# A change to a kernel

A Trainium2 kernel in Tile for eight cores. Each change is traced through the code before it is run; then its result is given, and at the end why.

## The inputs

From the reference program:

~~~python
kernel_name = 'mk_sandwich_d2_jaxref_r8_bdbc2e'
~~~

The reference program's inputs, by name, type and shape, before any split over the cores:

~~~text
L0_attn_hidden_states: bfloat16 [16, 256, 128]
L0_attn_Wq: bfloat16 [128, 128]
L0_attn_bq: bfloat16 [128]
L0_attn_Wk: bfloat16 [128, 128]
L0_attn_bk: bfloat16 [128]
L0_attn_Wv: bfloat16 [128, 128]
L0_attn_bv: bfloat16 [128]
L0_attn_Wo: bfloat16 [128, 128]
L0_attn_bo: bfloat16 [128]
L0_attn_ln_w: bfloat16 [128]
L0_attn_ln_b: bfloat16 [128]
L0_ffn_shared_w1: bfloat16 [512, 128]
L0_ffn_shared_w2: bfloat16 [128, 512]
L0_ffn_experts_w1: bfloat16 [8, 512, 128]
L0_ffn_experts_w2: bfloat16 [8, 128, 512]
L0_ffn_gate_w: bfloat16 [8, 128]
L1_attn_w_v: bfloat16 [128, 128]
L1_attn_b_v: bfloat16 [128]
L1_attn_w_wqk: bfloat16 [128, 256]
L1_attn_b_wqk: bfloat16 [256]
L1_attn_w_qk: bfloat16 [128, 256]
L1_attn_b_qk: bfloat16 [256]
L1_attn_w_out: bfloat16 [128, 128]
L1_attn_b_out: bfloat16 [128]
L1_attn_w_pos_embedding: bfloat16 [127]
L1_attn_pos_embedding: bfloat16 [511]
L1_ffn_Wr: bfloat16 [128, 16]
L1_ffn_Wg: bfloat16 [16, 128, 64]
L1_ffn_Wu: bfloat16 [16, 128, 64]
L1_ffn_Wd: bfloat16 [16, 64, 128]
L1_ffn_Sg: bfloat16 [128, 128]
L1_ffn_Su: bfloat16 [128, 128]
L1_ffn_Sd: bfloat16 [128, 128]
~~~

## The kernel

This version passes the check below.

~~~python
from itertools import zip_longest
import numpy as np
import concourse.bass as bass
import concourse.tile as tile
from concourse import mybir
F32 = mybir.dt.float32
BF = mybir.dt.bfloat16
ACT = mybir.ActivationFunctionType
OP = mybir.AluOpType
AX = mybir.AxisListType
PSUM = bass.MemoryType.PSUM
EPS = 1e-5
NB = 2
S = 256
D = 128
NH = 16
HD = 8
def input_shard_spec():
    eight = ("core_a", "core_b", "hbm")
    return {
        "L0_attn_hidden_states": (eight, None, None),
        "L0_ffn_experts_w1": (eight, None, None),
        "L0_ffn_experts_w2": (eight, None, None),
    }
def const_table():
    p = np.arange(128)
    bf = np.zeros((128, 384), np.float32)
    bf[p, p] = 1.0
    bf[0, 128:256] = 1.0
    bf[p, 256 + 127 - p] = 1.0
    words = (bf.view(np.uint32) >> 16).astype(np.uint16).view(np.float32)
    rest = np.zeros((128, 8), np.float32)
    rest[p, (p // HD) % 4] = 1.0
    rest[:, 4:6] = -0.5
    rest[:, 6] = EPS
    rest[:, 7] = EPS * EPS
    return np.concatenate([words, rest], axis=1)
class Net:
    def __init__(self, tc, ins, outs):
        self.tc, self.nc, self.outs = tc, tc.nc, outs
        self.starting, self.sides, self.rest, self.stT, self.loT = [], [], [None] * NB, [None] * NB, [None] * NB
        self.xT, self.G, self.CT, self.qk1 = [None] * NB, [None] * NB, [None] * NB, [None] * NB
        self.fill_from, self.xs, self.shift, self.fill = 3, [None] * NB, [None] * NB, []
        self.ins = {k: v[tuple(slice(None) for _ in v.shape)] for k, v in ins.items()}
    def load(self, cp):
        nc, ins = self.nc, self.ins
        t = lambda shape, dt, name: cp.tile(shape, dt, name=name)
        sync, act, gp = nc.sync, nc.scalar, nc.gpsimd
        self.x_bf = t([128, NB, 2, D], BF, "x_bf")
        xin = ins["L0_attn_hidden_states"]
        sync.dma_start(out=self.x_bf[:, 0], in_=xin[0].rearrange("(p i) d -> p i d", i=2))
        self.wqkv = t([128, 3, D], BF, "wqkv")
        self.cst = t([128, 200], F32, "cst")
        act.dma_start(out=self.cst[:], in_=nc.inline_tensor(const_table(), name="const_table")[:, :])
        self.lnwb = t([128, 2], BF, "lnwb")
        self.bqkv = t([128, 3 * D], BF, "bqkv")
        nc.vector.memset(self.bqkv[:], 0.0)
        sync.dma_start(out=self.lnwb[:, 0:1], in_=ins["L0_attn_ln_w"].unsqueeze(1))
        sync.dma_start(out=self.lnwb[:, 1:2], in_=ins["L0_attn_ln_b"].unsqueeze(1))
        for i, n in enumerate(("Wq", "Wk", "Wv")):
            sync.dma_start(out=self.wqkv[:, i], in_=ins["L0_attn_" + n][:, :])
        gp.dma_start(out=self.x_bf[:, 1], in_=xin[1].rearrange("(p i) d -> p i d", i=2))
        for i, n in enumerate(("bq", "bk", "bv")):
            sync.dma_start(out=self.bqkv[0:1, i * D:(i + 1) * D], in_=ins["L0_attn_" + n].unsqueeze(0))
        cb = self.cst[:].bitcast(BF)
        self.ident, self.row0, self.flip = cb[:, 0:128], cb[:, 128:256], cb[:, 256:384]
        self.maskf = self.cst[:, 192:196]
        self.nhalf = self.cst[:, 196:198]
        self.epsc = self.cst[:, 198:200]
        self.selm = t([128, 4, S], BF, "selm")
        gp.tensor_copy(self.selm[:], self.maskf.unsqueeze(2).broadcast_to([128, 4, S]))
        self.v1 = []
        for layer in range(2):
            row = []
            for b in range(NB):
                v = t([128, 2, NH, HD + 1], BF, f"v1_{layer}_{b}")
                gp.memset(v[:], 1.0)
                row.append(v)
            self.v1.append(row)
        self.vlh = [t([128, 2, NH, 2, HD + 1], BF, f"vlh{b}") for b in range(NB)]
        self.Cpad = [t([128, 2, 128], BF, f"Cpad{b}") for b in range(NB)]
        self.lnwbf = t([128, 2], F32, "lnwbf")
        nc.vector.tensor_copy(self.lnwbf[:], self.lnwb[:])
        self.bo = t([128, D], BF, "bo")
        sync.dma_start(out=self.bo[:], in_=ins["L0_attn_bo"].partition_broadcast(128))
        self.wo = t([128, D], BF, "wo")
        sync.dma_start(out=self.wo[:], in_=ins["L0_attn_Wo"][:, :])
        self.w1n = t([128, 2, 4, D], BF, "w1n")
        self.w2n = t([128, 2, 512], BF, "w2n")
        sync.dma_start(out=self.w1n[:, 0], in_=ins["L0_ffn_experts_w1"][0].rearrange("(p c) d -> p c d", c=4))
        sync.dma_start(out=self.w2n[:, 0], in_=ins["L0_ffn_experts_w2"][0])
        sync.dma_start(out=self.w1n[:, 1], in_=ins["L0_ffn_shared_w1"].rearrange("(p c) d -> p c d", c=4))
        sync.dma_start(out=self.w2n[:, 1], in_=ins["L0_ffn_shared_w2"][:, :])
        self.gw = t([128, D], BF, "gw")
        gp.memset(self.gw[:], 0.0)
        sync.dma_start(out=self.gw[0:8, :], in_=ins["L0_ffn_gate_w"][:, :])
        for b in range(NB):
            gp.memset(self.vlh[b][:], 0.0)
            gp.memset(self.Cpad[b][:], 0.0)
        self.selc = t([128, 8, 128], BF, "selc")
        gp.tensor_copy(self.selc[:].rearrange("p c (a f) -> p (c a) f", a=2), self.ident[:, 0:16].unsqueeze(2).broadcast_to([128, 16, 64]))
        self.wv1 = t([128, D], BF, "wv1")
        sync.dma_start(out=self.wv1[:], in_=ins["L1_attn_w_v"][:, :])
        self.wwqk = t([128, 2 * D], BF, "wwqk")
        sync.dma_start(out=self.wwqk[:], in_=ins["L1_attn_w_wqk"][:, :])
        self.wgqk = t([128, 2 * D], BF, "wgqk")
        sync.dma_start(out=self.wgqk[:], in_=ins["L1_attn_w_qk"][:, :])
        self.wout = t([128, D], BF, "wout")
        sync.dma_start(out=self.wout[:], in_=ins["L1_attn_w_out"][:, :])
        self.b1v = t([128, D], BF, "b1v")
        sync.dma_start(out=self.b1v[:], in_=ins["L1_attn_b_v"].partition_broadcast(128))
        self.b1o = t([128, D], BF, "b1o")
        sync.dma_start(out=self.b1o[:], in_=ins["L1_attn_b_out"].partition_broadcast(128))
        bq4 = t([128, 8], BF, "bq4")
        sync.dma_start(out=bq4[:, 0:2], in_=ins["L1_attn_b_wqk"].rearrange("(i p) -> p i", p=128))
        sync.dma_start(out=bq4[:, 2:4], in_=ins["L1_attn_b_qk"].rearrange("(i p) -> p i", p=128))
        sync.dma_start(out=bq4[:, 4:6], in_=ins["L1_attn_pos_embedding"][0:256].rearrange("(i p) -> p i", p=128))
        for h in range(2):
            sync.dma_start(out=bq4[h * 64:(h + 1) * 64, 6:7], in_=ins["L1_attn_w_pos_embedding"][0:64].unsqueeze(1))
        self.bq4r = bq4
        self.bq4 = t([128, 4], F32, "bq4f")
        self.posb = t([128, 3], F32, "posb")
        self.wr = t([128, 16], BF, "wr")
        sync.dma_start(out=self.wr[:], in_=ins["L1_ffn_Wr"][:, :])
        self.wg = t([128, 18, 64], BF, "wg")
        self.wu = t([128, 18, 64], BF, "wu")
        self.wd = t([128, 9, D], BF, "wd")
        for w, n, s in ((self.wg, "Wg", "Sg"), (self.wu, "Wu", "Su")):
            sync.dma_start(out=w[:, 16:18].rearrange("p a f -> p (a f)"), in_=ins["L1_ffn_" + s][:, :])
            sync.dma_start(out=w[:, 0:16], in_=ins["L1_ffn_" + n].rearrange("e d f -> d e f"))
        sync.dma_start(out=self.wd[:, 8], in_=ins["L1_ffn_Sd"][:, :])
        for h in range(2):
            sync.dma_start(out=self.wd[h * 64:(h + 1) * 64, 0:8],
                           in_=ins["L1_ffn_Wd"].rearrange("(c two) f d -> two f c d", two=2)[h])
        self.wt = [t([128, 2, 4, 128], BF, f"wt{e}") for e in range(2)]
        self.wall = t([128, 8, 2, 4, 128], BF, "wall")
        self.gwt = t([128, 8], BF, "gwt")
        self.rz = t([128, NB, 4, 32], F32, "rz")
        self.x1 = [t([128, 2, D], F32, f"xres{b}") for b in range(NB)]
    def prep_small(self):
        nc = self.nc
        ps = self.pp.tile([128, 128], BF, name="prep_ps", tag="ps1")
        nc.tensor.transpose(ps[:], self.gw[:], self.ident)
        nc.vector.tensor_copy(self.gwt[:], ps[:, 0:8])
        pf = self.pp.tile([128, 4], F32, name="flip_ps", tag="ps1")
        nc.tensor.matmul(pf[:, 0:3], self.flip, self.bq4r[:, 4:7], start=True, stop=True)
        nc.vector.tensor_copy(self.bq4[:], self.bq4r[:, 0:4])
        nc.vector.tensor_copy(self.posb[:, 0:1], pf[:, 1:2])
        nc.vector.tensor_copy(self.posb[:, 1:2], pf[:, 0:1])
        nc.vector.tensor_copy(self.posb[:, 2:3], pf[:, 2:3])
    def prep_w(self, e):
        nc = self.nc
        for half in range(2):
            ps = self.pp.tile([128, 4, 128], BF, name="prepw_ps", tag="ps1")
            for c in range(4):
                src = self.w2n[:, e].rearrange("p (q c) -> p c q", c=4)[:, c] if half else self.w1n[:, e, c]
                nc.tensor.transpose(ps[:, c], src, self.ident)
            nc.vector.tensor_copy(self.wt[e][:, half], ps[:])
    def prepare(self):
        yield 1.8
        self.prep_w(0)
        self.spread()
        yield 1.8
        self.prep_w(1)
        yield 1.8
        self.prep_small()
    def spread(self):
        with self.tc.collective(replica_groups=[list(range(8))], shared_outs=[self.wall[:]], sems=1) as cc:
            (recv,) = cc.sems
            flat = lambda a: a.rearrange("p a c q -> p (a c q)")
            cc.remote_dma_broadcast_einops(self.wall[:].rearrange("p r a c q -> p r (a c q)"), flat(self.wt[0][:]), remote_sem=recv, repeat="R p f -> S p R f")
            cc.wait_inc(recv, 16, acquire=[self.wall[:]])
    def weights(self, e, half):
        return self.wt[1][:, half] if e == 8 else self.wall[:, e, half]
    def stats(self, y, n, tag):
        nc, wp = self.nc, self.wp
        st = wp.tile([128, n, 6], F32, name="bnst", tag=tag + "st")
        mv = wp.tile([128, n, 2], F32, name="bnmv", tag=tag + "mv")
        for i in range(n):
            nc.vector.bn_stats(st[:, i], y[:, i])
        for i in range(n):
            nc.vector.bn_aggr(mv[:, i], st[:, i])
        return mv
    def rstd(self, mv, tag):
        nc, wp = self.nc, self.wp
        rs = wp.tile([128, 2], F32, name="rs", tag=tag + "rs")
        ve = wp.tile([128, 2], F32, name="ve", tag=tag + "ve")
        nc.vector.tensor_scalar(ve[:], mv[:, :, 1], EPS, None, OP.add)
        nc.gpsimd.tensor_tensor(rs[:], ve[:], self.nhalf, OP.pow)
        return rs
    def add_ln(self, b, y, x_in):
        nc, wp = self.nc, self.wp
        mv = self.stats(y, 2, "a")
        rs = self.rstd(mv, "a")
        for i in range(2):
            nc.vector.scalar_tensor_tensor(self.x1[b][:, i], y[:, i], rs[:, i:i + 1], x_in[:, i], OP.mult, OP.add)
        if self.shift[b] is None:
            self.shift[b] = wp.tile([128, 2], F32, name=f"shift{b}", bufs=1)
            nc.gpsimd.tensor_tensor(self.shift[b][:], mv[:, :, 0], rs[:], OP.mult)
        else:
            sh = wp.tile([128, 2], F32, name="sh", tag="sh")
            nc.gpsimd.tensor_tensor(sh[:], mv[:, :, 0], rs[:], OP.mult)
            nc.gpsimd.tensor_tensor(self.shift[b][:], self.shift[b][:], sh[:], OP.add)
    def ln(self, b):
        nc, wp = self.nc, self.wp
        mv = self.stats(self.x1[b], 2, "b")
        return mv, self.rstd(mv, "b")
    def attend(self, b, qT, kz, v1, bias=None, before=None, lag=3):
        nc = self.nc
        av = None
        todo = []
        state = {"first": True}
        def weigh(n):
            for kt, gp, jp, ex in todo[:n]:
                for gg in range(2):
                    for jj in range(2):
                        h = 4 * (2 * gp + gg) + 2 * jp + jj
                        for qt in range(2):
                            nc.tensor.matmul(av[:, qt, h], ex[:, gg, jj, qt * 128:(qt + 1) * 128], v1[:, kt, h],
                                             start=state["first"], stop=True, skip_group_check=True)
                            state["first"] = False
            del todo[:n]
        for c in range(8):
            kt, gp, jp = c // 4, c % 2, (c // 2) % 2
            sim = self.bp.tile([128, 2, 2, S], F32, name="sim", tag="big")
            for jj in range(2):
                for gg in range(2):
                    g, j = 2 * gp + gg, 2 * jp + jj
                    r = slice(32 * g, 32 * g + 32)
                    nc.tensor.matmul(sim[:, gg, jj], kz[r, j, kt * 128:(kt + 1) * 128], qT[r, :], start=True, stop=True)
            ex = self.wp.tile([128, 2, 2, S], BF, name="ex", tag="ex", bufs=6)
            nc.scalar.activation(ex[:], sim[:], ACT.Exp, bias=0.0 if bias is None else bias[:, kt:kt + 1])
            todo.append((kt, gp, jp, ex))
            if before is not None and c in before:
                before[c]()
            if c % 2 and c >= lag:
                if av is None:
                    av = self.pp.tile([128, 2, NH, HD + 1], F32, name="av", tag=f"ps{b}")
                weigh(2)
            yield 0.904
        self.rest[b] = lambda: (weigh(len(todo)), av)[1]
    def tick(self, dt):
        for side in self.sides:
            side[0] -= dt
        while self.sides:
            side = min(self.sides, key=lambda s: s[0])
            if side[0] > 0:
                break
            self.advance(side)
    def advance(self, side):
        with self.tc.high_priority(offset=400):
            dt = next(side[1], None)
        if dt is None:
            self.sides.remove(side)
        else:
            side[0] += dt
    def launch(self, gen):
        self.starting.append([0, gen])
    def run(self, main):
        for dt in main:
            self.tick(dt)
        for side in self.starting:
            self.sides.append(side)
            self.advance(side)
        self.starting = []
    def until(self, ready):
        while not ready():
            self.tick(max(0, min(s[0] for s in self.sides)))
    def normalise(self, av, rz, out):
        nc = self.nc
        nc.vector.reciprocal(rz, av[:, :, :, HD])
        nc.vector.tensor_tensor(out, av[:, :, :, 0:HD], rz.unsqueeze(3).broadcast_to([128, 2, NH, HD]), OP.mult)
    def transpose2(self, b, src, dst):
        nc = self.nc
        ps = self.pp.tile([128, 2, 128], BF, name="tp", tag=f"ps{b}")
        for i in range(2):
            nc.tensor.transpose(ps[:, i], src[:, i], self.ident)
        nc.vector.tensor_copy(dst, ps[:].rearrange("p i q -> p (i q)"))
    def start(self):
        nc, wp = self.nc, self.wp
        T = 4
        x = self.x_bf[:].rearrange("p b i d -> p (b i) d")
        st = wp.tile([128, T, 6], F32, name="st0", bufs=1)
        mv = wp.tile([128, T, 2], F32, name="mv0", bufs=1)
        rs = wp.tile([128, 2, T], F32, name="rs0", bufs=1)
        sd = wp.tile([128, 2, T], F32, name="sd0", bufs=1)
        dummy = wp.tile([128, 2], F32, name="dummy", bufs=1)
        nc.vector.memset(dummy[:], 0.0)
        nc.scalar.activation(dummy[:, 0:1], dummy[:, 1:2], ACT.Sqrt)
        self.L = wp.tile([128, T, D], F32, name="L", bufs=1)
        xi = wp.tile([128, T, D], BF, name="xi", bufs=1)
        self.qT0, self.kz0 = [None] * NB, [None] * NB
        def one(b):
            bs = slice(2 * b, 2 * b + 2)
            for i in (2 * b, 2 * b + 1):
                nc.vector.bn_stats(st[:, i], x[:, i])
                nc.vector.bn_aggr(mv[:, i], st[:, i])
            nc.scalar.activation(sd[:, 1, bs], mv[:, bs, 1], ACT.Sqrt, bias=self.epsc[:, 1:2], scale=1.0 + EPS)
            nc.scalar.activation(sd[:, 0, bs], mv[:, bs, 1], ACT.Sqrt, bias=self.epsc[:, 0:1])
            nc.vector.reciprocal(rs[:, 1, bs], sd[:, 1, bs])
            for i in (2 * b, 2 * b + 1):
                nc.vector.tensor_scalar(xi[:, i], x[:, i], mv[:, i, 0:1], rs[:, 1, i:i + 1], OP.subtract, OP.mult)
            yield
            xps = self.pp.tile([128, 2, 128], BF, name="xps", tag=f"ps{b}")
            for i in range(2):
                nc.tensor.transpose(xps[:, i], xi[:, 2 * b + i], self.ident)
            xT = wp.tile([128, S], BF, name="xT0")
            nc.vector.tensor_scalar(xT[:], xps[:].rearrange("p i q -> p (i q)"), self.lnwbf[:, 0:1], self.lnwbf[:, 1:2], OP.mult, OP.add)
            yield
            ss = wp.tile([128, 2, 32], F32, name="ss0")
            qk = wp.tile([128, 2, 2 * D], BF, name="qk0")
            qkv = self.bp.tile([128, 2, 512], F32, name="qkvps", tag="big")
            pss = [qkv[:, i, 0:3 * D] for i in range(2)]
            for i in range(2):
                nc.tensor.matmul(pss[i], self.row0, self.bqkv[:], start=True, stop=False)
            for i in range(2):
                nc.tensor.matmul(pss[i], xT[:, i * 128:(i + 1) * 128], self.wqkv[:].rearrange("p a d -> p (a d)"), start=False, stop=True)
            for i in range(2):
                sq = wp.tile([128, 2 * D], F32, name="sq0")
                nc.scalar.activation(sq[:], pss[i][:, 0:2 * D], ACT.Square)
                nc.vector.reduce_sum(ss[:, i], sq[:].rearrange("p (h d) -> p h d", d=HD), axis=AX.X)
            nrm = wp.tile([128, 2, 32], F32, name="nrm0")
            rn = wp.tile([128, 2, 32], F32, name="rn0")
            nc.scalar.activation(nrm[:], ss[:], ACT.Sqrt)
            nc.vector.reciprocal(rn[:], nrm[:])
            for i in range(2):
                nc.vector.scalar_tensor_tensor(qk[:, i].rearrange("p (h d) -> p h d", d=HD), rn[:, i].unsqueeze(2).broadcast_to([128, 32, HD]), 1e12,
                                               pss[i][:, 0:2 * D].rearrange("p (h d) -> p h d", d=HD), OP.min, OP.mult)
            for i in range(2):
                nc.scalar.copy(self.v1[0][b][:, i, :, 0:HD], pss[i][:, 2 * D:].rearrange("p (h d) -> p h d", d=HD))
            yield
            tps = self.pp.tile([128, 2, 2, 128], BF, name="qkT", tag=f"ps{b}")
            for a in range(2):
                for i in range(2):
                    nc.tensor.transpose(tps[:, a, i], qk[:, i, a * D:(a + 1) * D], self.ident)
            qT = wp.tile([128, S], BF, name=f"qT0_{b}", bufs=1)
            kz = wp.tile([128, 4, S], BF, name=f"kz0_{b}", bufs=1)
            nc.scalar.copy(qT[:], tps[:, 0].rearrange("p i q -> p (i q)"))
            kT = tps[:, 1].rearrange("p i q -> p (i q)")
            nc.vector.tensor_tensor(kz[:], kT.unsqueeze(1).broadcast_to([128, 4, S]), self.selm[:], OP.mult)
            self.qT0[b], self.kz0[b] = qT, kz
        for _ in zip_longest(*(one(b) for b in range(NB))):
            pass
        gp = nc.gpsimd
        nm = wp.tile([128, T], F32, name="nm0", bufs=1)
        self.Lh = wp.tile([128, T, D], BF, name="Lh", bufs=1)
        self.Ll = wp.tile([128, T, D], BF, name="Ll", bufs=1)
        nc.vector.reciprocal(rs[:, 0], sd[:, 0])
        gp.tensor_scalar(nm[:], mv[:, :, 0], -1.0, None, OP.mult)
        for i in range(T):
            gp.tensor_scalar(self.L[:, i], x[:, i], nm[:, i:i + 1], rs[:, 0, i:i + 1], OP.add, OP.mult)
            gp.tensor_tensor(self.L[:, i], self.L[:, i], self.bo[:], OP.add)
            gp.tensor_copy(self.Lh[:, i], self.L[:, i])
            gp.tensor_tensor(self.Ll[:, i], self.L[:, i], self.Lh[:, i], OP.subtract)
    def settle(self, b, stage, name):
        wp = self.wp
        yield 1.8
        av = self.rest[b]()
        st = wp.tile([128, 2, NH, HD], BF, name=f"state{name}", tag="state")
        self.normalise(av, self.rz[:, b, stage].rearrange("p (q h) -> p q h", q=2), st[:])
        yield 1.9
        sT = wp.tile([128, S], BF, name=f"stateT{name}", tag="stateT")
        self.transpose2(b, st[:].rearrange("p q h d -> p q (h d)"), sT[:])
        self.stT[b] = sT
        yield 0.7
    def l0_step(self, b, step):
        yield from self.attend(b, self.qT0[b], self.kz0[b], self.v1[0][b])
        self.launch(self.l0_after1(b) if step == 0 else self.l0_after2(b))
    def l0_after1(self, b):
        self.qT0[b] = None
        yield from self.settle(b, 0, "1")
        self.qT0[b] = self.stT[b]
    def l0_after2(self, b):
        nc = self.nc
        yield from self.settle(b, 1, "2")
        sT = self.stT[b]
        ops = self.pp.tile([128, 2, D], F32, name="ops", tag=f"ps{b}")
        for i in range(2):
            nc.tensor.matmul(ops[:, i], self.ident, self.Lh[:, 2 * b + i], start=True, stop=False)
            nc.tensor.matmul(ops[:, i], self.ident, self.Ll[:, 2 * b + i], start=False, stop=False)
            nc.tensor.matmul(ops[:, i], sT[:, i * 128:(i + 1) * 128], self.wo[:], start=False, stop=True)
        self.add_ln(b, ops, self.x_bf[:, b])
        yield from self.normed_T(b, True)
        self.l0_gate(b)
    def normed_T(self, b, split):
        nc, wp = self.nc, self.wp
        mv, rs = self.ln(b)
        hi = wp.tile([128, 2, D], BF, name="xhi", tag="xhi")
        xT = wp.tile([128, S], BF, name="xTn", tag="xTn")
        for i in range(2):
            nc.vector.tensor_scalar(hi[:, i], self.x1[b][:, i], mv[:, i, 0:1], rs[:, i:i + 1], OP.subtract, OP.mult)
        if split:
            nm = wp.tile([128, 2], F32, name="nmx", tag="nmx")
            xn = wp.tile([128, 2, D], F32, name="xn", tag="xn")
            nc.gpsimd.tensor_scalar(nm[:], mv[:, :, 0], -1.0, None, OP.mult)
            for i in range(2):
                nc.gpsimd.tensor_scalar(xn[:, i], self.x1[b][:, i], nm[:, i:i + 1], rs[:, i:i + 1], OP.add, OP.mult)
        yield 5.0 if split else 6.0
        ps = self.pp.tile([128, 2, 128], BF, name="xnps", tag=f"ps{b}")
        for i in range(2):
            nc.tensor.transpose(ps[:, i], hi[:, i], self.ident)
        if not split:
            nc.vector.tensor_copy(xT[:].rearrange("p (q i) -> p i q", i=2), ps[:])
            self.xT[b] = xT
            yield 0.7
            return
        nc.vector.tensor_copy(xT[:], ps[:].rearrange("p i q -> p (i q)"))
        self.xT[b] = xT
        lo = wp.tile([128, 2, D], BF, name="xlo", tag="xlo")
        loT = wp.tile([128, S], BF, name="xloT", tag="xloT")
        nc.vector.tensor_tensor(lo[:], xn[:], hi[:], OP.subtract)
        yield 0.9
        self.transpose2(b, lo, loT[:])
        self.loT[b] = loT
        yield 0.7
    def gate_logits(self, b, w, n):
        nc = self.nc
        ps = self.pp.tile([128, 2, n], F32, name="glps", tag=f"ps{b}")
        for i in range(2):
            for a, x in enumerate((self.xT[b], self.loT[b])):
                nc.tensor.matmul(ps[:, i], x[:, i * 128:(i + 1) * 128], w[:], start=(a == 0), stop=(a == 1))
        return ps
    def l0_gate(self, b):
        nc, wp = self.nc, self.wp
        lg = self.gate_logits(b, self.gwt, 8)
        m8 = wp.tile([128, 2, 8], F32, name="m8", tag="m8")
        mid = wp.tile([128, 2], F32, name="mid", tag="mid")
        th = wp.tile([128, 2, 8], F32, name="th8", tag="th8")
        G = wp.tile([128, 2, 8], F32, name="G", tag="G")
        for i in range(2):
            nc.vector.max(m8[:, i], lg[:, i])
        nc.vector.tensor_tensor(mid[:], m8[:, :, 0], m8[:, :, 1], OP.add)
        nc.vector.tensor_scalar(mid[:], mid[:], -0.5, None, OP.mult)
        for i in range(2):
            nc.scalar.activation(th[:, i], lg[:, i], ACT.Tanh, bias=mid[:, i:i + 1])
        nc.vector.tensor_scalar(th[:], th[:], 0.5, 0.5, OP.mult, OP.add)
        for i in range(2):
            nc.vector.scalar_tensor_tensor(G[:, i], lg[:, i], m8[:, i, 1:2], th[:, i], OP.is_ge, OP.mult)
        self.G[b] = G
    def l0_ffn(self, b):
        nc, wp = self.nc, self.wp
        xT = self.xT[b]
        acc = wp.tile([128, 2, D], F32, name="facc", tag="facc")
        todo = []
        def down(e, hs, yp):
            for i in range(2):
                for c in range(4):
                    nc.tensor.matmul(yp[:, i], hs[:, c, i * 128:(i + 1) * 128], self.weights(e, 1)[:, c], start=(c == 0), stop=(c == 3))
            if e == 8:
                nc.vector.tensor_copy(acc[:], yp[:])
            else:
                for i in range(2):
                    nc.vector.scalar_tensor_tensor(acc[:, i], yp[:, i], self.G[b][:, i, e:e + 1], acc[:, i], OP.mult, OP.add)
        for n, e in enumerate((8, 0, 1, 2, 3, 4, 5, 6, 7, None, None)):
            if e is not None:
                hp = self.fp.tile([128, 4, S], F32, name="hp", tag="hp")
                for c in range(4):
                    nc.tensor.matmul(hp[:, c], self.weights(e, 0)[:, c], xT[:], start=True, stop=True)
                hs = wp.tile([128, 4, S], BF, name="hs", tag="hs", bufs=4)
                nc.scalar.activation(hs[:], hp[:], ACT.Silu)
                todo.append((e, hs))
            if n > 1:
                yp = self.fp.tile([128, 2, D], F32, name="yp", tag="yp")
                if todo[0][0] != 8:
                    self.until(lambda: self.G[b] is not None)
                down(*todo.pop(0), yp)
            yield 1.07
        self.xT[b] = None
        self.launch(self.l1_pre(b, acc))
    def l1_pre(self, b, acc):
        nc, wp = self.nc, self.wp
        self.add_ln(b, acc, self.x1[b][:])
        yield from self.normed_T(b, False)
        xT = self.xT[b]
        v1, vlh = self.v1[1][b], self.vlh[b]
        qT, kz = [None, None], [None, None]
        for a, w in ((1, self.wwqk), (0, self.wgqk)):
            bi = 2 if a == 0 else 0
            pq = self.pp.tile([128, 2, S], F32, name="pq", tag=f"ps{b}")
            for c in (1, 0):
                nc.tensor.matmul(pq[:, c], w[:, c * D:(c + 1) * D], xT[:], start=True, stop=True)
            kb = wp.tile([128, S], BF, name="kb", tag=f"kb{a}")
            nc.vector.tensor_scalar(kb[:], pq[:, 1], self.bq4[:, bi + 1:bi + 2], None, OP.add)
            q = wp.tile([128, S], BF, name="q1", tag=f"q1{a}")
            nc.vector.tensor_scalar(q[:], pq[:, 0], self.bq4[:, bi:bi + 1], None, OP.add)
            k = wp.tile([128, 4, S], BF, name="k1", tag=f"k1{a}")
            nc.vector.tensor_tensor(k[:], kb[:].unsqueeze(1).broadcast_to([128, 4, S]), self.selm[:], OP.mult)
            qT[a], kz[a] = q, k
            if a == 1:
                yield 1.2
            if a == 1:
                vp = self.pp.tile([128, 2, D], F32, name="v1ps", tag=f"ps{b}")
                for i in range(2):
                    nc.tensor.matmul(vp[:, i], xT[:, i * 128:(i + 1) * 128], self.wv1[:], start=True, stop=True)
                for i in range(2):
                    nc.vector.tensor_tensor(v1[:, i, :, 0:HD], vp[:, i].rearrange("p (h d) -> p h d", d=HD),
                                            self.b1v[:].rearrange("p (h d) -> p h d", d=HD), OP.add)
                for hf in range(2):
                    hs = slice(hf * 64, (hf + 1) * 64)
                    nc.gpsimd.tensor_copy(vlh[hs, :, :, hf], v1[hs])
                yield 0.9
        self.qk1[b] = (qT, kz)
    def l1_attn(self, b):
        nc, wp = self.nc, self.wp
        qT, kz = self.qk1[b]
        v1, vlh = self.v1[1][b], self.vlh[b]
        exs = []
        for gp in range(2):
            sim = self.bp.tile([128, 2, 2, 4, 64], F32, name="wsim", tag="big")
            for i in range(2):
                for j in range(4):
                    for gg in range(2):
                        for hf in range(2):
                            r = slice(32 * (2 * gp + gg), 32 * (2 * gp + gg) + 32)
                            w0 = i * 128 + hf * 64
                            nc.tensor.matmul(sim[hf * 64:(hf + 1) * 64, gg, i, j], kz[1][r, j, w0:w0 + 64], qT[1][r, w0:w0 + 64],
                                             start=True, stop=True)
            ex = wp.tile([128, 2, 2, 4, 64], BF, name="wex", tag="wex")
            nc.scalar.activation(ex[:], sim[:], ACT.Exp, bias=self.posb[:, 2:3], scale=HD ** -0.5)
            exs.append(ex)
            yield 1.0
        wT = wp.tile([128, S], BF, name="wT", tag="wT")
        wst = wp.tile([128, 2, NH, HD], BF, name="wst", tag="wst")
        def weigh():
            wav = self.pp.tile([128, NH, 2, HD + 1], F32, name="wav", tag=f"ps{b}")
            for gp in range(2):
                for i in range(2):
                    for gg in range(2):
                        for j in range(4):
                            h = 4 * (2 * gp + gg) + j
                            nc.tensor.matmul(wav[64 * i:64 * i + 64, h], exs[gp][:, gg, i, j], vlh[:, i, h].rearrange("p a d -> p (a d)"),
                                             start=(gp + gg + j == 0), stop=True, skip_group_check=True)
            rzw = self.rz[:, b, 3].rearrange("p (f h) -> p h f", f=2)
            nc.vector.reciprocal(rzw, wav[:, :, :, HD])
            nc.vector.tensor_tensor(wst[:].rearrange("p f h d -> p h f d"), wav[:, :, :, 0:HD], rzw.unsqueeze(3).broadcast_to([128, NH, 2, HD]), OP.mult)
        def turn():
            wps = self.pp.tile([128, 2, 128], BF, name="wtp", tag=f"ps{b}")
            for f in range(2):
                nc.tensor.transpose(wps[:, f], wst[:, f].rearrange("p h d -> p (h d)"), self.ident)
            nc.vector.tensor_copy(wT[:].rearrange("p (i f q) -> p f i q", i=2, f=2), wps[:].rearrange("p f (i q) -> p f i q", i=2))
        yield from self.attend(b, qT[0], kz[0], v1, bias=self.posb, before={1: weigh, 4: turn}, lag=5)
        self.xT[b] = None
        self.launch(self.l1_after(b, wT))
    def l1_after(self, b, wT):
        nc, wp = self.nc, self.wp
        yield from self.settle(b, 2, "3")
        sT = self.stT[b]
        ops = self.pp.tile([128, 2, D], F32, name="ops1", tag=f"ps{b}")
        for i in range(2):
            nc.tensor.matmul(ops[:, i], self.row0, self.b1o[:], start=True, stop=False)
            for a, z in enumerate((wT, sT)):
                nc.tensor.matmul(ops[:, i], z[:].rearrange("p (q i) -> p i q", i=2)[:, i], self.wout[:], start=False, stop=(a == 1))
        self.add_ln(b, ops, self.x1[b][:])
        yield from self.normed_T(b, True)
        yield from self.l1_gate(b)
    def l1_gate(self, b):
        nc, wp = self.nc, self.wp
        lg = self.gate_logits(b, self.wr, 16)
        m8 = wp.tile([128, 2, 8], F32, name="m8b", tag="m8")
        nm = wp.tile([128, 2], F32, name="nm", tag="nm")
        th = wp.tile([128, 2, 16], F32, name="th16", tag="th16")
        zs = wp.tile([128, 2], F32, name="zs", tag="zs")
        mk = wp.tile([128, 2, 16], F32, name="mk", tag="mk")
        C = self.Cpad[b]
        for i in range(2):
            nc.vector.max(m8[:, i], lg[:, i])
        nc.vector.tensor_scalar(nm[:], m8[:, :, 0], -0.5, None, OP.mult)
        for i in range(2):
            nc.scalar.activation(th[:, i], lg[:, i], ACT.Tanh, bias=nm[:, i:i + 1], scale=0.5)
        for i in range(2):
            nc.vector.tensor_scalar(mk[:, i], lg[:, i], m8[:, i, 1:2], None, OP.is_ge)
        nc.vector.tensor_scalar(th[:], th[:], -0.5, 0.5, OP.mult, OP.add)
        nc.vector.reciprocal(th[:], th[:])
        nc.vector.tensor_scalar(th[:], th[:], -1.0, None, OP.add)
        nc.vector.reduce_sum(zs[:], th[:], axis=AX.X)
        nc.vector.tensor_tensor(mk[:], mk[:], th[:], OP.mult)
        nc.vector.reciprocal(zs[:], zs[:])
        nc.vector.tensor_tensor(C[:, :, 0:16], mk[:], zs[:].unsqueeze(2).broadcast_to([128, 2, 16]), OP.mult)
        yield 3.0
        CT = wp.tile([128, S], BF, name="CT", tag="CT")
        self.transpose2(b, C, CT[:])
        self.CT[b] = CT
    def l1_ffn(self, b, mine):
        nc, wp = self.nc, self.wp
        xT = self.xT[b]
        p = wp.tile([128, 9, S], BF, name="p1", tag="p1")
        h = wp.tile([128, 8, S], BF, name="h1", tag="h1")
        for (c0, c1) in ((8, 9), (0, 2), (2, 4), (4, 6), (6, 8)):
            n = c1 - c0
            gu = self.bp.tile([128, 2, 2, S], F32, name="gu", tag="big")
            for a, w in enumerate((self.wg, self.wu)):
                for c in range(c0, c1):
                    nc.tensor.matmul(gu[:, a, c - c0], w[:, 2 * c:2 * c + 2].rearrange("p a f -> p (a f)"), xT[:], start=True, stop=True)
            sg = wp.tile([128, 2, S], BF, name="sg", tag="sg", bufs=3)
            nc.scalar.activation(sg[:, 0:n], gu[:, 0, 0:n], ACT.Silu)
            nc.vector.tensor_tensor(p[:, c0:c1], gu[:, 1, 0:n], sg[:, 0:n], OP.mult)
            yield 0.6
        self.until(lambda: self.CT[b] is not None)
        CT = self.CT[b]
        cb = [self.bp.tile([128, 4, S], F32, name="cb", tag="big") for _ in range(2)]
        cs = wp.tile([128, 4, S], BF, name="cs", tag="cs")
        yp = self.bp.tile([128, 2, 512], F32, name="yp1", tag="big")
        def down(c, src):
            for i in range(2):
                nc.tensor.matmul(yp[:, i, 0:D], src[:, i * 128:(i + 1) * 128], self.wd[:, c], start=(c == 8), stop=(c == 7))
        for q, c in ((0, 0), (1, 0), (0, 2), (1, 2)):
            for d in range(c, c + 2):
                nc.tensor.matmul(cb[q][:, d], self.selc[:, 4 * q + d], CT[:], start=True, stop=True)
            if q:
                nc.scalar.copy(cs[:, c:c + 2], cb[q][:, c:c + 2])
        down(8, p[:, 8])
        for q, c in ((0, 0), (0, 2), (1, 0), (1, 2)):
            nc.vector.tensor_tensor(h[:, 4 * q + c:4 * q + c + 2], (cs if q else cb[0])[:, c:c + 2], p[:, 4 * q + c:4 * q + c + 2], OP.mult)
        for c in range(8):
            down(c, h[:, c])
        yp = yp[:, :, 0:D]
        mv = self.stats(yp, 2, "a")
        rs = self.rstd(mv, "a")
        yield 0.5
        t = wp.tile([128, 2, D], F32, name="lnt2", tag="lnt")
        sh = wp.tile([128, 2], F32, name="sh2", tag="sh")
        nc.gpsimd.tensor_tensor(sh[:], mv[:, :, 0], rs[:], OP.mult)
        nc.gpsimd.tensor_tensor(sh[:], self.shift[b][:], sh[:], OP.add)
        for i in range(2):
            nc.vector.scalar_tensor_tensor(t[:, i], yp[:, i], rs[:, i:i + 1], self.x1[b][:, i], OP.mult, OP.add)
        for i in range(2):
            nc.vector.tensor_scalar(mine[:, i], t[:, i], sh[:, i:i + 1], None, OP.subtract)
def kernel(tc, ins, outs):
    nc = tc.nc
    out = outs[0]
    net = Net(tc, ins, outs)
    with tc.sbuf_pool(name="const", bufs=1) as cp:
        net.load(cp)
        mine = cp.tile([128, NB, 2, D], BF, name="mine")
        every = [cp.tile([128, 8, 2 * D], BF, name=f"every{b}") for b in range(NB)]
        with tc.sbuf_pool(name="work", bufs=2) as wp, tc.psum_pool(name="ps", bufs=1) as pp:
            net.wp, net.pp = wp, pp
            order = tc.manual_schedule(engines={mybir.EngineType.PE})
            with tc.psum_pool(name="big", bufs=3) as bp:
                net.bp = bp
                order.__enter__()
                net.start()
                net.sides.append([0, net.prepare()])
                for step in range(2):
                    for b in range(NB):
                        net.until(lambda: net.qT0[b] is not None)
                        net.run(net.l0_step(b, step))
            with tc.psum_pool(name="ffn", bufs=2, reuse_waits="tile") as fp:
                net.fp = fp
                for b in range(NB):
                    net.until(lambda: net.xT[b] is not None)
                    net.run(net.l0_ffn(b))
            with tc.psum_pool(name="big1", bufs=3, reuse_waits="tile") as bp:
                net.bp = bp
                for b in range(NB):
                    net.until(lambda: net.qk1[b] is not None)
                    net.run(net.l1_attn(b))
                for b in range(NB):
                    net.until(lambda: net.xT[b] is not None)
                    net.run(net.l1_ffn(b, mine[:, b]))
                    with tc.collective(replica_groups=[list(range(8))], shared_outs=[every[b][:]], sems=1) as cc:
                        (recv,) = cc.sems
                        cc.remote_dma_broadcast_einops(every[b][:], mine[:, b].rearrange("p i d -> p (i d)"), remote_sem=recv, repeat="R p f -> S p R f")
                        cc.wait_inc(recv, 16, acquire=[every[b][:]])
                    nc.sync.dma_start(out=out[:, :, :].rearrange("(r b) (p i) d -> b p r (i d)", b=NB, i=2)[b], in_=every[b][:])
                order.__exit__(None, None, None)
~~~

## The check

Each version is built for the chip and then run in the instruction-level simulator with its race detector on. The run must end, and the outputs must be finite and agree with the reference within bounds. A version can fail by a data race, a semaphore race, a deadlock, NaN or inf, wrong values, a read of memory that it has not written, or a refusal by the build. The simulator fills memory that was never written with NaN and refuses most reads of bytes that still belong to an earlier tile. Tile gives a tile its slot at its first write; tiles of one tag take their slots in the order in which the code first writes them, while other ready work may be reordered; a deadlock over slots is found when the kernel is built.

## Change 1, to the kernel above

~~~diff
--- before.py
+++ after.py
@@ -135,6 +135,8 @@
         self.wt = [t([128, 2, 4, 128], BF, f"wt{e}") for e in range(2)]
         self.wall = t([128, 8, 2, 4, 128], BF, "wall")
         self.gwt = t([128, 8], BF, "gwt")
+        self.ones = t([128, 128], BF, "ones")
+        gp.memset(self.ones[:], 1.0)
         self.rz = t([128, NB, 4, 32], F32, "rz")
         self.x1 = [t([128, 2, D], F32, f"xres{b}") for b in range(NB)]
     def prep_small(self):
@@ -289,7 +291,7 @@
         nc.scalar.activation(dummy[:, 0:1], dummy[:, 1:2], ACT.Sqrt)
         self.L = wp.tile([128, T, D], F32, name="L", bufs=1)
         xi = wp.tile([128, T, D], BF, name="xi", bufs=1)
-        self.qT0, self.kz0 = [None] * NB, [None] * NB
+        self.qT0, self.kz0, self.q0 = [None] * NB, [None] * NB, [None] * NB
         def one(b):
             bs = slice(2 * b, 2 * b + 2)
             for i in (2 * b, 2 * b + 1):
@@ -339,6 +341,7 @@
             kT = tps[:, 1].rearrange("p i q -> p (i q)")
             nc.vector.tensor_tensor(kz[:], kT.unsqueeze(1).broadcast_to([128, 4, S]), self.selm[:], OP.mult)
             self.qT0[b], self.kz0[b] = qT, kz
+            self.q0[b] = qT
         for _ in zip_longest(*(one(b) for b in range(NB))):
             pass
         gp = nc.gpsimd
@@ -553,6 +556,112 @@
         self.add_ln(b, ops, self.x1[b][:])
         yield from self.normed_T(b, True)
         yield from self.l1_gate(b)
+    def check_sums(self, flag):
+        gp, wp = self.nc.gpsimd, self.wp
+        rz = self.rz[:].rearrange("p b s n -> p (b s n)")
+        n = NB * 4 * 32
+        lo = wp.tile([128, n], F32, name="in_lo", bufs=1)
+        hi = wp.tile([128, n], F32, name="in_hi", bufs=1)
+        gp.tensor_scalar(lo[:], rz, 1e-26, None, OP.is_gt)
+        gp.tensor_scalar(hi[:], rz, 1e26, None, OP.is_lt)
+        gp.tensor_tensor(lo[:], lo[:], hi[:], OP.mult)
+        while n > 1:
+            n //= 2
+            gp.tensor_tensor(lo[:, 0:n], lo[:, 0:n], lo[:, n:2 * n], OP.mult)
+        gp.tensor_copy(flag, lo[:, 0:1])
+    def count(self, flags):
+        nc, wp = self.nc, self.wp
+        ps = self.pp.tile([128, 8], F32, name="good_ps", tag="ps0")
+        nc.tensor.matmul(ps[0:1, :], self.ones[:, 0:1], flags, start=True, stop=True)
+        least = wp.tile([1, 1], mybir.dt.int32, name="least", bufs=1)
+        nc.vector.tensor_reduce(least[:], ps[0:1, :], axis=AX.X, op=OP.min)
+        return least
+    def key_rows(self):
+        nc, wp = self.nc, self.wp
+        ps = self.sp.tile([128, 4, S], F32, name="rows_ps", tag="sim")
+        dg = wp.tile([128, 3, 128], BF, name="dg", bufs=1)
+        for a in range(3):
+            nc.vector.tensor_scalar(dg[:, a], self.ident, self.posb[:, a:a + 1], None, OP.mult)
+            nc.tensor.matmul(ps[:, a, 0:128], self.ones[:], dg[:, a], start=True, stop=True)
+        self.grow = wp.tile([128, 1, S], F32, name="grow", bufs=1)
+        self.wrow = wp.tile([128, 2, S], F32, name="wrow", bufs=1)
+        for a in range(2):
+            nc.vector.tensor_copy(self.grow[:, 0, a * 128:(a + 1) * 128], ps[:, a, 0:128])
+        nc.vector.memset(self.wrow[:], -1e30)
+        for qt in range(2):
+            for hf in range(2):
+                w = 2 * qt + hf
+                nc.vector.tensor_copy(self.wrow[64 * hf:64 * hf + 64, qt, 64 * w:64 * w + 64], ps[64 * hf:64 * hf + 64, 2, 0:64])
+    def attend_max(self, b, qT, kz, v1, bias=None, scale=1.0):
+        nc, wp = self.nc, self.wp
+        av = self.pp.tile([128, 2, NH, HD + 1], F32, name="avm", tag=f"ps{b}")
+        for qt in range(2):
+            for g in range(4):
+                r = slice(32 * g, 32 * g + 32)
+                sim = self.sp.tile([128, 4, S], F32, name="simm", tag="sim")
+                for j in range(4):
+                    nc.tensor.matmul(sim[:, j], qT[r, qt * 128:(qt + 1) * 128], kz[r, j, :], start=True, stop=True)
+                z = wp.tile([128, 4, S], F32, name="zm", tag="zm")
+                if bias is None:
+                    nc.vector.tensor_copy(z[:], sim[:])
+                else:
+                    row = bias[:, min(qt, bias.shape[1] - 1)]
+                    nc.vector.scalar_tensor_tensor(z[:], sim[:], scale, row.unsqueeze(1).broadcast_to([128, 4, S]), OP.mult, OP.add)
+                nm = wp.tile([128, 4], F32, name="nmm", tag="nmm")
+                nc.vector.reduce_max(nm[:], z[:], axis=AX.X)
+                nc.vector.tensor_scalar(nm[:], nm[:], -1.0, None, OP.mult)
+                ex = wp.tile([128, 4, S], BF, name="exm", tag="exm")
+                for j in range(4):
+                    nc.scalar.activation(ex[:, j], z[:, j], ACT.Exp, bias=nm[:, j:j + 1])
+                pt = self.sp.tile([128, 4, 2, 128], BF, name="exps", tag="ext")
+                for j in range(4):
+                    for kt in range(2):
+                        nc.tensor.transpose(pt[:, j, kt], ex[:, j, kt * 128:(kt + 1) * 128], self.ident)
+                exT = wp.tile([128, 4, 2, 128], BF, name="exTm", tag="exTm")
+                nc.vector.tensor_copy(exT[:], pt[:])
+                for j in range(4):
+                    for kt in range(2):
+                        nc.tensor.matmul(av[:, qt, 4 * g + j], exT[:, j, kt], v1[:, kt, 4 * g + j], start=(kt == 0), stop=(kt == 1),
+                                         skip_group_check=True)
+        return av
+    def window_max(self, b):
+        wp = self.wp
+        qT, kz = self.qk1[b]
+        av = self.attend_max(b, qT[1], kz[1], self.v1[1][b], self.wrow, HD ** -0.5)
+        wst = wp.tile([128, 2, NH, HD], BF, name="wstm", tag="wstm")
+        self.normalise(av, self.rz[:, b, 3].rearrange("p (q h) -> p q h", q=2), wst[:])
+        wT = wp.tile([128, S], BF, name="wTm", tag="wTm")
+        self.transpose2(b, wst[:].rearrange("p q h d -> p q (h d)"), wT[:])
+        return wT
+    def again(self, mine):
+        tc = self.tc
+        self.xT, self.G, self.CT, self.qk1 = [None] * NB, [None] * NB, [None] * NB, [None] * NB
+        self.shift = [None] * NB
+        drain = lambda: self.until(lambda: not self.sides)
+        with tc.psum_pool(name="safe0", bufs=2) as self.sp:
+            self.key_rows()
+            for b in range(NB):
+                for after, qT in ((self.l0_after1, self.q0[b]), (self.l0_after2, None)):
+                    av = self.attend_max(b, qT or self.stT[b], self.kz0[b], self.v1[0][b])
+                    self.rest[b] = lambda av=av: av
+                    for _ in after(b):
+                        pass
+        with tc.psum_pool(name="safef", bufs=2) as self.fp:
+            for b in range(NB):
+                self.run(self.l0_ffn(b))
+            drain()
+        with tc.psum_pool(name="safe1", bufs=2) as self.sp:
+            for b in range(NB):
+                wT = self.window_max(b)
+                qT, kz = self.qk1[b]
+                av = self.attend_max(b, qT[0], kz[0], self.v1[1][b], self.grow)
+                self.rest[b] = lambda av=av: av
+                for _ in self.l1_after(b, wT):
+                    pass
+        with tc.psum_pool(name="safeg", bufs=3) as self.bp:
+            for b in range(NB):
+                self.run(self.l1_ffn(b, mine[b]))
+            drain()
     def l1_gate(self, b):
         nc, wp = self.nc, self.wp
         lg = self.gate_logits(b, self.wr, 16)
@@ -631,8 +740,16 @@
     net = Net(tc, ins, outs)
     with tc.sbuf_pool(name="const", bufs=1) as cp:
         net.load(cp)
-        mine = cp.tile([128, NB, 2, D], BF, name="mine")
-        every = [cp.tile([128, 8, 2 * D], BF, name=f"every{b}") for b in range(NB)]
+        width = [2 * D + 2, 2 * D]
+        packed = [cp.tile([128, width[b]], BF, name=f"mine{b}") for b in range(NB)]
+        mine = [packed[b][:, 0:2 * D].rearrange("p (i d) -> p i d", i=2) for b in range(NB)]
+        every = [cp.tile([128, 8, width[b]], BF, name=f"every{b}") for b in range(NB)]
+        def send(b):
+            with tc.collective(replica_groups=[list(range(8))], shared_outs=[every[b][:]], sems=1) as cc:
+                (recv,) = cc.sems
+                cc.remote_dma_broadcast_einops(every[b][:], packed[b][:], remote_sem=recv, repeat="R p f -> S p R f")
+                cc.wait_inc(recv, 16, acquire=[every[b][:]])
+            nc.sync.dma_start(out=out[:, :, :].rearrange("(r b) (p i) d -> b p r (i d)", b=NB, i=2)[b], in_=every[b][:, :, 0:2 * D])
         with tc.sbuf_pool(name="work", bufs=2) as wp, tc.psum_pool(name="ps", bufs=1) as pp:
             net.wp, net.pp = wp, pp
             order = tc.manual_schedule(engines={mybir.EngineType.PE})
@@ -657,10 +774,14 @@
                     net.run(net.l1_attn(b))
                 for b in range(NB):
                     net.until(lambda: net.xT[b] is not None)
-                    net.run(net.l1_ffn(b, mine[:, b]))
-                    with tc.collective(replica_groups=[list(range(8))], shared_outs=[every[b][:]], sems=1) as cc:
-                        (recv,) = cc.sems
-                        cc.remote_dma_broadcast_einops(every[b][:], mine[:, b].rearrange("p i d -> p (i d)"), remote_sem=recv, repeat="R p f -> S p R f")
-                        cc.wait_inc(recv, 16, acquire=[every[b][:]])
-                    nc.sync.dma_start(out=out[:, :, :].rearrange("(r b) (p i) d -> b p r (i d)", b=NB, i=2)[b], in_=every[b][:])
+                    if b == 0:
+                        net.check_sums(packed[0][:, 2 * D:2 * D + 1])
+                    net.run(net.l1_ffn(b, mine[b]))
+                    send(b)
+                least = net.count(every[0][:, :, 2 * D])
                 order.__exit__(None, None, None)
+            worst = nc.values_load(least[0:1, 0:1], min_val=0, max_val=128)
+            with tc.If(worst < 128):
+                net.again(mine)
+                for b in range(NB):
+                    send(b)
~~~

### Trace

1. Hunks in order.
 - `load`: new const tile `ones` [128,128] BF, memset on GpSimd.
 - `start`: `self.q0[b] = qT` keeps a reference to the bufs=1 tile.
 - New `check_sums`: reads all of `rz` (256 fp32 columns per partition), uses work tiles `in_lo` and `in_hi`, and writes one BF column.
 - New `count`: one matmul into tag `ps0`, then a reduce to int32.
 - New `key_rows`, `attend_max`, `window_max`, `again`: a second network pass, with PSUM tags `sim` and `ext`.
 - `kernel`: `mine` becomes `packed[0]` [128,258] and `packed[1]` [128,256]; `every[0]` grows to [128,8,258]; `send` wraps the collective; `check_sums` is called before `l1_ffn(0)`; `count`, `values_load` and `tc.If` follow.

2. `ones`. `gp.memset(self.ones[:], 1.0)` covers the whole tile before `count` and `key_rows` read it. The matmul in `count` has stationary [128,1] and moving [128,8], with output [1,8] in one bank. The column `every[0][:, :, 2 * D]` holds 8 strided BF values, each written by the broadcast and acquired by `cc.wait_inc(recv, 16, ...)`. This is legal.

3. PSUM of the new pools. `ps0` and `ps1` take 2 banks. `simm` is 4*256*4 = 4096 bytes, 2 banks, times 2 bufs = 4. `exps` is 4*2*128*2 = 2048 bytes, 1 bank, times 2 = 2. The total is 8 banks, and `big1` is closed before `safe0` opens. `safef`: `hp` 2 banks and `yp` 1 bank, times 2 = 6. `safeg`: 3*2 = 6. All fit.

4. Accumulation in `attend_max`. Does `start=(kt == 0)` on many heads in one bank destroy partial sums? The Trainium skill's PSUM page says that a first matmul clears the bits of the whole bank for the quadrants written, but not the data. Here each head's kt=0 is followed at once by its kt=1, so no other group is open in between. No sum is lost.

5. `check_sums` operands. `rz` is SBUF fp32 and GpSimd reads SBUF only, so placement is legal. The tree runs n = 128, 64, ..., 1, each trip multiplying two disjoint halves of 256, 128, ..., 2 columns. The result in column 0 is copied to `packed[0][:, 256:257]`.

6. Who writes the 256 columns of `rz` before that read? Column index is b*128 + stage*32 + n. Stages 0 and 1 come from `l0_after1` and `l0_after2`. Stage 3 comes from `weigh` in `l1_attn`, called at c = 1. Stage 2 comes from `settle(b, 2, "3")` inside the side generator `l1_after(b)`. No memset of `rz` exists. Question: has `l1_after(1)` reached `normalise` when `check_sums` is called?

7. Clock of the sides. `l1_after(b)` is launched at the end of `l1_attn(b)`. `run` appends it at 0 and advances it once, to `yield 1.8`, which precedes `av = self.rest[b]()` and `self.normalise(...)`. So stage 2 is written only after 1.8 further units of ticking.
 - Is there extra ticking between the two `l1_attn` runs? `l1_pre(1)` needs 6.0 + 0.7 + 1.2 + 0.9 = 8.8 after its launch at the end of `l0_ffn(1)`. `l1_attn(0)` ticks 2*1.0 + 8*0.904 = 9.232, so `qk1[1]` is already set and `until` does not tick.

8. For b = 0: `l1_after(0)` writes stage 2 at 1.8, transposes at 3.7, starts the output projection at 4.4 and passes `yield 5.0` at 9.4, where `self.xT[0]` is set. `l1_attn(1)` supplies 9.232 ticks, leaving 0.168. Then `l1_after(1)` is launched and stands at 1.8. `until(lambda: net.xT[b] is not None)` for b = 0 ticks by the minimum, 0.168; side 0 advances and sets `xT[0]`; the loop ends. Side 1 stands at about 1.632, still before `normalise`.

9. The next line is `if b == 0: net.check_sums(...)`. In program order its two `gp.tensor_scalar` instructions read columns 192..223 (b=1, stage 2), whose first writer, `nc.vector.reciprocal(rz, ...)` in `settle(1, 2, "3")`, is traced later, during `l1_ffn(0)`. Dependencies follow tracing order, so the later write is held behind this read rather than the reverse. Columns 0..191 and 224..255 are already written. High priority cannot help: a write traced after the read is ordered after it. The read therefore meets never-written bytes, NaN in the simulator, on every schedule.

10. Could an earlier value lie there? `rz` is a tile of the bufs=1 pool `cp`, with a slot of its own and no earlier user. If the read were tolerated, NaN compared with is_gt and is_lt would presumably give 0, the flag 0, and the `If` would be taken needlessly; that is a consequence, not a rescue.

11. Column 257 of `packed[0]`. `check_sums` writes `2 * D:2 * D + 1`, `l1_ffn` writes 0:256, and nothing writes 257. `send(0)` broadcasts `packed[0][:]`, all 258 columns, so a second unwritten read follows. Its copy is never used: `out` takes 0:256 and `count` takes 256.

12. Second pass, briefly. `send(b)` inside the `If` reuses `every[b]`; every core counts the same 8 flags, so all should branch alike. `key_rows` fills `wrow` with -1e30 before the 64-column blocks, so no gap remains there. New work tiles add roughly 22 KiB, with a total far below 208 KiB.

13. Weighing. The read of `rz` columns 192..223 before their writer is certain and comes first; the padding column comes second, at `send(0)`. The version is expected to fail at the GpSimd read of unwritten `rz`. A NaN report is the nearest alternative wording, and a build refusal around the branch remains possible.

Verdict before the run: it reads memory that it has not written, or goes out of bounds (chance of passing: 6 in 100).

### Result

The version read memory that it had not written, or went out of bounds.

~~~text
concourse.bass_interp.WorkerFailure: Worker process crashed during simulation: 1 (exit code 1), 2 (exit code 1), 3 (exit code 1), 4 (exit code 1), 5 (exit code 1), 6 (exit code 1), 7 (exit code 1), 8 (exit code 1)
Worker 1 raised RuntimeError: Attempt to read data for sbuf tensor rz_187 (id: 45) accessed memory that's partially uninitialized
(The other workers' errors are in this exception's `raised`, and on stderr.)
~~~

## Trying a fix

Steps 6 to 9 found this: `rz_187` is `rz`, partially uninitialized in columns 192..223 when `check_sums` reads it. The check must follow `l1_after(1)`'s stage-2 `normalise`, yet precede `send(0)`. Step 11's unwritten column 257, which `send(0)` reads, needs a value too.

~~~diff
--- before.py
+++ after.py
@@ -743,4 +743,5 @@
         width = [2 * D + 2, 2 * D]
         packed = [cp.tile([128, width[b]], BF, name=f"mine{b}") for b in range(NB)]
+        nc.gpsimd.memset(packed[0][:, 2 * D:2 * D + 2], 1.0)
         mine = [packed[b][:, 0:2 * D].rearrange("p (i d) -> p i d", i=2) for b in range(NB)]
         every = [cp.tile([128, 8, width[b]], BF, name=f"every{b}") for b in range(NB)]
@@ -775,7 +776,7 @@
                 for b in range(NB):
                     net.until(lambda: net.xT[b] is not None)
+                    net.run(net.l1_ffn(b, mine[b]))
                     if b == 0:
                         net.check_sums(packed[0][:, 2 * D:2 * D + 1])
-                    net.run(net.l1_ffn(b, mine[b]))
                     send(b)
                 least = net.count(every[0][:, :, 2 * D])
~~~

The five yields of 0.6 in `l1_ffn(0)` tick 3.0, beyond the 1.632 left to `l1_after(1)`, so all 256 columns are written before the moved check. The memset fills column 257, and the flag later overwrites column 256. No new pool space is needed. Normal sums should give a count of 128 on every core. The remaining risk is a hidden fault in `count`, `values_load` or the branch with its collectives. Chance of passing: 80 in 100.

The patched version passed the check.

The pass confirms that both unwritten reads are gone; neither hunk was tested alone, and the patched version was not run on a chip. The patch cures the fault: the flag now depends on all the written sums. It gives up the check's place ahead of `l1_ffn(0)`, and its order rests on tick counts, with no explicit wait. An `until` on the finished settle, placed before the check, would state that order.

## Why change 1 failed

Tile's dependencies follow tracing order, so a reader traced before the only writer can never wait for it. The rule comes from the stated check, which refuses a read of memory never written. Before the change, each reader of `rz` took only the slice that the `nc.vector.reciprocal` traced just before it had written, in `normalise` or in the `weigh` of `l1_attn`, so the missing memset did no harm. The fault is real on a chip as well, since the branch flag would be computed from leftover bytes; whether outputs would change was not run.

The trace in hindsight. The forecast was right. Steps 7 to 9 decided it, and their clock recounts correctly.

False: step 12, "New work tiles add roughly 22 KiB"; the listed shapes sum to 24,356 bytes, about 23.8 KiB, before padding. Its "far below 208 KiB" rests on a total that was not formed; the patched version with the same tiles builds.

The result settles the doubt of step 13 between a NaN report and a refused read. Step 10's guess about NaN comparisons was not run.

The second fault, step 11's unwritten padding column, was masked by the first failure and never run alone. The patched version does not have it, because a memset fills that column before `send(0)`.

To carry over. When a new read covers a whole buffer that side generators fill slice by slice, run their tick clock to the call and check that every slice's writer is traced first; when a payload is widened, check that each added column that is sent has a writer.
